# A change to a kernel

A Trainium2 kernel in raw Bass. Each change is traced through the code before it is run; then its result is given, and at the end why.

## The inputs

The reference program's inputs, by name, type and shape:

~~~text
x: float32 [4, 512, 128]
ctx_1024: float32 [4, 154, 128]
mask_Bx1xSxS2_if1: int32 [4, 1, 512, 154]
L0_xattn_w_sim: float32 [384]
L0_xattn_b_sim: float32 [1]
L0_xattn_W_qv: float32 [512, 128]
L0_xattn_b_qv: float32 [128]
L0_ffn_Wg: float32 [128, 8]
L0_ffn_bg: float32 [8]
L0_ffn_W0: float32 [8, 128, 512]
L0_ffn_b0: float32 [8, 512]
L0_ffn_W1: float32 [8, 128, 512]
L0_ffn_b1: float32 [8, 512]
L0_ffn_W2: float32 [8, 512, 128]
L0_ffn_b2: float32 [8, 128]
L1_xattn_Wv: float32 [8, 8]
L1_xattn_Wk: float32 [8, 8]
L1_xattn_Wq: float32 [8, 8]
L1_xattn_Wo: float32 [128, 128]
L1_xattn_bo: float32 [128]
L1_ffn_wg: float32 [128, 8]
L1_ffn_W1: float32 [8, 128, 512]
L1_ffn_b1: float32 [8, 512]
L1_ffn_W2: float32 [8, 512, 128]
L1_ffn_b2: float32 [8, 128]
L2_xattn_ln_gamma: float32 [128]
L2_xattn_ln_beta: float32 [128]
L2_xattn_w_q: float32 [128, 1024]
L2_xattn_w_kv: float32 [128, 2048]
L2_xattn_w_out: float32 [1024, 128]
L2_xattn_b_out: float32 [128]
L2_xattn_gate: float32 [1]
L2_ffn_wg: float32 [128, 8]
L2_ffn_w1: float32 [8, 128, 256]
L2_ffn_w2: float32 [8, 256, 128]
L3_xattn_w_q: float32 [128, 1024]
L3_xattn_w_k: float32 [128, 1024]
L3_xattn_w_v: float32 [128, 1024]
L3_xattn_w_o: float32 [1024, 128]
L3_ffn_W_router: float32 [128, 8]
L3_ffn_b_router: float32 [8]
L3_ffn_W1: float32 [8, 128, 512]
L3_ffn_b1: float32 [8, 512]
L3_ffn_W2: float32 [8, 512, 128]
L3_ffn_b2: float32 [8, 128]
~~~

## The kernel

This version passes the check below. Parts that the changes do not touch are left out, as marked.

~~~python
import concourse.bass as bass
from concourse import mybir
from contextlib import ExitStack
def xattn_moe_stack(nc, t, out):
    F32, F32R, BF16 = mybir.dt.float32, mybir.dt.float32r, mybir.dt.bfloat16
    U32, I32 = mybir.dt.uint32, mybir.dt.int32
    ALU, ACT, AX = mybir.AluOpType, mybir.ActivationFunctionType, mybir.AxisListType
    B, S, D = t["x"].shape
    SK = t["ctx_1024"].shape[1]
    P = 128
    TB = S // P
    NT = B * TB
    KC = 2
    CK = SK // KC
    E = t["L0_ffn_Wg"].shape[1]
    HEADS = 16
# ... lines 17 to 22 stand in the diff
    FFN = [
        dict(w1="L0_ffn_W1", w0="L0_ffn_W0", w2="L0_ffn_W2", wg="L0_ffn_Wg", bg="L0_ffn_bg", b2="L0_ffn_b2", act=ACT.Silu),
        dict(w1="L1_ffn_W1", w0=None, w2="L1_ffn_W2", wg="L1_ffn_wg", bg=None, b2="L1_ffn_b2", act=ACT.Gelu),
        dict(w1="L2_ffn_w1", w0=None, w2="L2_ffn_w2", wg="L2_ffn_wg", bg=None, b2=None, act=ACT.Gelu),
        dict(w1="L3_ffn_W1", w0=None, w2="L3_ffn_W2", wg="L3_ffn_W_router", bg="L3_ffn_b_router", b2="L3_ffn_b2", act=ACT.Relu),
    ]
    for l, f in enumerate(FFN):
        f["act_copies"] = l in (0, 2)
        f["nc"] = t[f["w1"]].shape[2] // P
    KB = [1 + l * E * B for l in range(5)]
    AB = [1 + sum(f["nc"] for f in FFN[:l]) * E * B for l in range(5)]
    WB = [sum(3 if f["w0"] else 2 for f in FFN[:l]) * 16 * (E // 2) for l in range(5)]
    ATT = [None, dict(hg=4, dh=8, scale=D ** -0.5), dict(hg=2, dh=64, scale=64 ** -0.5), dict(hg=2, dh=64, scale=64 ** -0.5)]
    for a in ATT[1:]:
        a["ng"] = HEADS // a["hg"]
        a["rows"] = P // a["hg"]
        a["nh"] = a["hg"] // 2
    JOBS = [("q", 0), ("k", 0), ("q", 1), ("q", 2), ("q", 3), ("k", 1), ("v", 0), ("v", 1)]
    NJ = len(JOBS)
    def before(count):
        out_, n = [0, 1], 1
        for a in ATT[1:]:
            n += count(a) * a["ng"]
            out_.append(n)
        return out_
    GB = before(lambda a: 1)
# ... lines 49 to 53 left out
    def wait(eng, sem, value):
        if not isinstance(value, int) or value > 0:
            eng.wait_ge(sem, value)
    def at(g, k, c):
        return g[0] * k + (g[1] * k + c)
    def one(i):
        return slice(i, i + 1) if isinstance(i, int) else bass.ds(i, 1)
    with ExitStack() as ctx:
        def sb(name, shape, dt=F32):
            return ctx.enter_context(nc.sbuf_tensor(name, shape, dt))
# ... lines 64 to 71 left out
        xnT = sb("xnT", [P, B * S])
        acc = sb("acc", [P, B * S])
# ... lines 74 to 83 left out
        sel_all = sb("sel_all", [LO + E, E + 1, P], F32R)
        sel_slot = [sb(f"sel_slot{u}", [LO + E, P], F32R) for u in range(2)]
# ... lines 86 to 106 left out
        b0_slot = [sb(f"b0_slot{u}", [P, 4]) for u in range(2)]
# ... lines 108 to 113 left out
        nm0 = sb("nm0", [1, B * S], F32R)
# ... lines 115 to 119 left out
        xhc = sb("xhc", [P, S])
# ... lines 121 to 126 left out
        q_s = sb("q_s", [P, 2, B * S], F32R)
        q_h = sb("q_h", [P, 2, S], F32R)
# ... lines 129 to 137 left out
        h_room, h_room_r = sb_two("h_room", [P, 2 * 4 * S])
        p_room, p_room_r = sb_two("p_room", [P, 4 * KC * S])
        prob = [r[0:CK, n * KC * S:(n + 1) * KC * S].rearrange("p (c s) -> p c s", c=KC) for r in (p_room, h_room) for n in range(4)]
        rsum = sb("rsum", [P, S])
        oT = sb("oT", [P, S])
        wg = sb("wg", [P, 4, E])
        bg = sb("bg", [P, 2, E])
        b2 = sb("b2", [E, 3, D])
# ... lines 146 to 148 left out
        ixf = sb("ixf", [P, NT, 2])
        oh = sb("oh", [P, 2, NT, E])
        dexp = sb("dexp", [P, NT, E])
        r_d = sb("r_d", [P, NT])
        r_e = sb("r_e", [P, NT])
        r_s = sb("r_s", [P, NT])
        r_w = sb("r_w", [P, 2, NT])
        cum = [sb(f"cum{n}", [P, NT, E]) for n in range(2)]
        comb = sb("comb", [P, NT, E])
        comb2 = sb("comb2", [P, NT, E])
        cTf = xn_tok[0:E, :, :].rearrange("p n d -> p (n d)")
        cT = sb("cT", [LO + E, B * S], F32R)
        w1_s = [sb(f"w1_s{u}", [P, 4 * P]) for u in range(2)]
        w0_s = [v_room[:, 0:4 * P], keys0[:, 0:4 * P]]
        w2_s = [sb(f"w2_s{u}", [P, 4, D]) for u in range(2)]
        w0_lo = sb("w0_lo", [P, 4 * P], F32R)
        x_hi, x_lo = q_s[:, 0, :], q_s[:, 1, :]
        kz_flat = kz[:, :, :].rearrange("p j s -> p (j s)")
        k_flat = [k[:, :, :].rearrange("p j s -> p (j s)") for k in (k_hi, k_lo)]
        w1_p = [[kz_flat[:, (2 * u + n) * 4 * P:(2 * u + n + 1) * 4 * P] for n in range(2)] for u in range(2)]
        w0_p = [[q_h[:, 0, :], v_room_r[:, 4 * P:8 * P]], [q_h[:, 1, :], w0_lo[:, :]]]
        w2_p = [[k[:, u * 4 * P:(u + 1) * 4 * P] for k in k_flat] for u in range(2)]
        h_p = [[r[:, n * 4 * S:(n + 1) * 4 * S].rearrange("p (c s) -> p c s", c=4) for r in (h_room_r, p_room_r)] for n in range(2)]
        mask_i = h_room[:, 0:NT * SK].bitcast(I32).rearrange("p (n s) -> p n s", n=NT)
        gS = [xhc, oT]
        hqT = [p_room[:, (4 + u) * S:(5 + u) * S] for u in range(2)]
# ... lines 175 to 182 stand in the diff
        ps = ctx.enter_context(nc.psum_tensor("ps", [P, 8, 512], F32))
        in_x = sem("in_x")
        in_ctx = sem("in_ctx")
        in_vec = sem("in_vec")
        in_mask = sem("in_mask")
        in_ffn = sem("in_ffn")
        in_l1 = sem("in_l1")
        zeroed = sem("zeroed")
        const_g = sem("const_g")
        const_v = sem("const_v")
        vec = sem("vec")
        ctxT_ps = sem("ctxT_ps"); ctxT_ok = sem("ctxT_ok")
        bias_ps = sem("bias_ps"); bias_ok = sem("bias_ok")
        mb_ok = sem("mb_ok")
        gate_ok = sem("gate_ok")
        ln_var = sem("ln_var"); ln_rstd = sem("ln_rstd"); ln_ok = sem("ln_ok")
        xT_ps = sem("xT_ps"); xT_ok = sem("xT_ok")
        x_new = sem("x_new"); accT_ps = sem("accT_ps")
        z_pre = sem("z_pre"); z_cps = sem("z_cps"); z_c = sem("z_c")
        z_sc = sem("z_sc"); z_mx = sem("z_mx"); z_mT = sem("z_mT"); z_nm = sem("z_nm"); z_bm = sem("z_bm")
        z_bps = sem("z_bps"); z_nb = sem("z_nb"); z_eb = sem("z_eb"); z_hps = sem("z_hps"); z_hc = sem("z_hc")
        z_s = sem("z_s"); z_p = sem("z_p"); z_o = sem("z_o"); z_f = sem("z_f"); z_y = sem("z_y"); z_acc = sem("z_acc")
        a_ld = sem("a_ld"); a_kz = sem("a_kz"); a_w = sem("a_w"); a_wo = sem("a_wo")
        a_pj = sem("a_pj"); a_hi = sem("a_hi"); a_pd = sem("a_pd")
        a_s = sem("a_s"); a_m = sem("a_m"); a_e = sem("a_e"); a_sm = sem("a_sm"); a_r = sem("a_r"); a_z = sem("a_z")
        a_t = sem("a_t"); a_ta = sem("a_ta"); a_td = sem("a_td"); a_pv = sem("a_pv"); a_o = sem("a_o")
        a_y = sem("a_y"); a_acc = sem("a_acc"); a_zero = sem("a_zero"); a_fin = sem("a_fin")
        f_lg = sem("f_lg"); f_d = sem("f_d"); f_e = sem("f_e"); f_oh = sem("f_oh"); f_rank = sem("f_rank")
        f_comb = sem("f_comb"); f_cps = sem("f_cps"); f_cf = sem("f_cf"); f_c = sem("f_c")
        f_ips = sem("f_ips"); f_init = sem("f_init")
        f_w = [sem("f_w0"), sem("f_w1")]
        f_ws = [sem("f_ws0"), sem("f_ws1")]
        f_wh = sem("f_wh"); f_sel = sem("f_sel"); f_xh = sem("f_xh"); f_xl = sem("f_xl"); f_hh = sem("f_hh"); f_hl = sem("f_hl")
        f_wps = sem("f_wps"); f_wr = sem("f_wr")
        f_h = sem("f_h"); f_a = sem("f_a"); f_hd = sem("f_hd"); f_y = sem("f_y"); f_yd = sem("f_yd")
        l1_rep = sem("l1_rep"); f_init2 = sem("f_init2"); f_ym = sem("f_ym")
        out_sem = sem("out_sem")
        block = ctx.enter_context(nc.Block())
        def bsl(b):
            return slice(b * S, (b + 1) * S)
        def tiles(b):
            return slice(b * TB, (b + 1) * TB)
# ... lines 225 to 229 left out
        def _(sp):
# ... lines 231 to 245 left out
            for n, l in enumerate((0, 1, 3)):
                sp.dma_start(b2[:, n, :], t[FFN[l]["b2"]]).then_inc(in_ffn, 16)
# ... lines 248 to 251 left out
            wait(sp, zeroed, 1)
# ... lines 253 to 260 left out
            def group_weights(l):
# ... lines 262 to 282 left out
                with sp.Fori(1, a["ng"]) as g:
                    load(g)
            def load_expert(f, u, e):
                n = f["nc"]
                for name, dst in (("w1", w1_s[u]), ("w0", w0_s[u])):
# ... lines 288 to 292 left out
            for l, f in enumerate(FFN[:NL_FFN]):
                if l == 0:
                    sp.wait_ge(z_s, B)
                for u in range(2):
                    wait(sp, f_ws[u], l * E // 2)
                    load_expert(f, u, u)
                with sp.Fori(0, E // 2 - 1) as i:
                    for u in range(2):
                        sp.wait_ge(f_ws[u], i + (l * E // 2 + 1))
# ... lines 302 to 312 left out
        def _(pool):
# ... lines 314 to 320 left out
            pool.memset(sel_src[:, :, :], 0.0).then_inc(const_g, 1)
# ... lines 322 to 329 left out
            pool.affine_select(out=sel_src[:, :, :], in_=sel_src[:, :, :], compare_op=ALU.not_equal, fill=1.0, base=0,
                               pattern=[[-1, E], [0, P]], channel_multiplier=1).then_inc(const_g, 1)
            pool.wait_ge(const_g, 4)
            pool.affine_select(out=sel_src[:, :, :], in_=sel_src[:, :, :], compare_op=ALU.not_equal, fill=1.0, base=-LO,
# ... lines 334 to 337 left out
            def rstd(j):
                for b in range(B):
                    pool.wait_ge(ln_var, B * j + b + 1)
                    pool.tensor_tensor(ln_r[:, tiles(b)], ln_v[:, tiles(b)], mhalf[:, tiles(b)], ALU.pow).then_inc(ln_rstd, 1)
            def normalise(l):
                NM = B * TB * ATT[l]["nh"]
                with pool.Fori(0, ATT[l]["ng"]) as g:
                    for m in range(NM):
                        pool.wait_ge(a_r, g * NM + (MB[l] + m + 1))
                        u = m % NPT
                        pool.tensor_tensor(pt[u], pt[u], rc[:, u, :].rearrange("p (h a) -> p h a", a=1).broadcast_to([P, 2, SK]),
                                           ALU.mult).then_inc(a_z, 1)
            def split_weights(l):
                f = FFN[l]
                n = f["nc"]
                nd = 3 if f["w0"] else 2
                def split(i, u):
                    pool.wait_ge(f_w[u], i * (16 * nd) + (WB[l] + 16 * nd))
                    pairs = [(w1_s[u][:, 0:n * P], w1_p[u]), (w2_s[u][:, 0:n, :].rearrange("p c d -> p (c d)"), w2_p[u])]
                    if f["w0"]:
                        pairs.append((w0_s[u], w0_p[u]))
                    for w, (hi, lo) in pairs:
                        ins = pool.tensor_tensor(hi[:, 0:n * P], w, ones[:, 0:1].broadcast_to([P, n * P]), ALU.mult)
                    ins.then_inc(f_wh, 1)
                    pool.wait_ge(f_wh, i * 2 + (E * l + u + 1))
                    for w, (hi, lo) in pairs:
# ... lines 364 to 369 stand in the diff
                        pool.wait_ge(f_y, i * (2 * B) + (KB[l] + B * (u + 1) - 2 * B))
                        split(i, u)
            j = 0
            for s in range(N_SUB):
                l = s // 2
                rstd(j)
                j += 1
                if s == 4:
                    rstd(j)
                    j += 1
                if s % 2:
                    split_weights(l)
                elif l:
                    normalise(l)
        @block.scalar
        def _(act):
            start_at_one(act, (f_wr, f_a, f_hh, a_hi, a_e, a_ta, a_o))
            def copy_(out_, in_, sem_, **kw):
                return act.activation(out_, in_, ACT.Identity, **kw).then_inc(sem_, 1)
            for m in range(2):
                act.wait_ge(ctxT_ps, m + 1)
                copy_(ctxT[:, m * 2 * SK:(m + 1) * 2 * SK], ps[:, m, 0:2 * SK], ctxT_ok)
            act.wait_ge(bias_ps, 1)
            copy_(biasT[:, 0:P], ps[:, 2, 0:P], bias_ok)
            act.wait_ge(in_vec, 16 * 9)
            act.activation(tgate[:, :], gate[:, :], ACT.Tanh).then_inc(gate_ok, 1)
            def xT(s):
                if s == 4:
                    act.wait_ge(const_v, 1)
                for b in range(B):
                    act.wait_ge(xT_ps, B * s + b + 1)
                    if s == 4:
                        act.activation(xnT[:, bsl(b)], ps[:, b, :], ACT.Identity, bias=beta[:, 0:1], scale=gamma[:, 0:1]).then_inc(xT_ok, 1)
                    else:
                        copy_(xnT[:, bsl(b)], ps[:, b, :], xT_ok, **(dict(scale=ATT[s // 2]["scale"]) if s in (2, 6) else {}))
                if s % 2:
                    for b in range(B):
                        copy_(x_hi[:, bsl(b)], ps[:, b, :], f_xh)
            def attention0():
                act.wait_ge(z_cps, 1)
                copy_(cj[:, :], ps[0:CK, 4, 0:B * KC], z_c, bias=b_sim[0:CK, 0:1])
                for b in range(B):
                    act.wait_ge(z_mT, b + 1)
                    act.activation(nm0[:, bsl(b)], ps[0:1, 6, :], ACT.Copy, scale=-1.0).then_inc(z_nm, 1)
# ... lines 414 to 416 left out
                for b in range(B):
                    act.activation(eb[:, tiles(b)], mx0b[:, tiles(b)], ACT.Exp, bias=nbmax[:, b:b + 1]).then_inc(z_eb, 1)
                act.wait_ge(z_c, 1)
                for b in range(B):
# ... lines 421 to 423 left out
                    for c in range(KC):
                        n = b * KC + c
                        act.activation(prob[b % 2][:, c, :], ps[0:CK, c, :], ACT.Exp, bias=cj[:, n:n + 1]).then_inc(z_p, 1)
# ... lines 427 to 430 left out
            def y_out(b):
                act.wait_ge(z_y, b + 1)
                copy_(acc[:, bsl(b)], ps[:, 6 + b % 2, :], z_acc, bias=b_qv[:, 0:1])
            def attention(l):
# ... lines 435 to 437 left out
                def high(g, n):
                    kind, b = JOBS[n]
                    act.wait_ge(a_pj, at(g, NJ, JB[l] + n + 1))
                    ks = slice(b * 2 * SK, (b + 1) * 2 * SK)
                    if l == 1:
                        if kind == "k" or n >= 2:
                            act.wait_ge(a_pd, at(g, NJ, JB[l] + n - (0 if kind == "k" else 1)))
                        if kind == "q":
                            ins = act.activation(q_h[:, n % 2, :], ps[:, 2 + n % 4, :], ACT.Identity)
                        else:
                            ins = act.activation(kz_h[:, :], ps[:, 2 + n % 4, 0:2 * SK], ACT.Identity)
                    elif kind == "q":
                        ins = act.activation(q_s[:, 0, bsl(b)], ps[:, 2 + n % 4, :], ACT.Identity)
                    else:
                        for i in range(hg):
                            r = slice(rows * i, rows * i + rows)
                            ins = act.activation(k_hi[r, i, ks], ps[r, 2 + n % 4, 0:2 * SK], ACT.Identity)
                    ins.then_inc(a_hi, 1)
                def exps(g, m):
                    act.wait_ge(a_m, at(g, NM, MB[l] + m + 1))
                    for j in range(2):
                        ins = act.activation(pt[m % NPT][:, j, :], ps[:, m % 2, j * SK:(j + 1) * SK], ACT.Exp, bias=nmx[:, m % NPT, j:j + 1])
                    ins.then_inc(a_e, 1)
                def copy_first(g, p):
                    if p >= 0:
                        act.wait_ge(a_t, at(g, NP, PB[l] + p + 1))
                        act.activation(prob[(p // nh % 2) * hg + 2 * (p % nh)][:, :, :], ps[0:CK, 2:4, :], ACT.Identity).then_inc(a_ta, 1)
                def copy_out(g, b):
                    if b >= 0:
                        act.wait_ge(a_pv, at(g, B, OB[l] + b + 1))
                        act.wait_ge(a_y, at(g, B, OB[l] + b))
                        act.activation(oT[:, :], ps[:, 6, :], ACT.Identity).then_inc(a_o, 1)
# ... lines 470 to 494 left out
                with act.Fori(0, a["ng"] - 1) as i:
# ... lines 496 to 500 left out
            def ffn(l):
# ... lines 502 to 507 left out
                    act.activation(r_e[:, :], r_d[:, :], ACT.Exp).then_inc(f_e, 1)
                for b in range(B):
                    act.wait_ge(f_cps, B * l + b + 1)
                    copy_(cTf[:, bsl(b)], ps[0:E, 6 + b % 2, :], f_cf)
                if f["b2"]:
                    for b in range(B):
                        act.wait_ge(f_ips, B * IB[l] + b + 1)
                        copy_(acc[:, bsl(b)], ps[:, 4 + b % 2, :], f_init)
                act.preload_act_table(f["act"])
                with act.Fori(0, E // 2) as i:
                    def wait_unit(sem_, A):
                        act.wait_ge(sem_, i * (2 * B * n) + A)
                    def weights_copy(k):
                        K = KB[l] + k
                        act.wait_ge(f_wps, i * (2 * B) + (K + 1))
                        wait(act, f_ym, i * (2 * B) + (K if k == 0 else K - 1))
                        act.activation(wrep[:, k % 2, :], ps[:, 6 + k % 2, :], ACT.Identity).then_inc(f_wr, 1)
                    for k in range(2 * B):
                        u = k // B
                        h_hi = h_p[k % 2][0]
                        for c in range(n):
                            A = AB[l] + n * k + c
                            bias = {} if l == 2 else dict(bias=b1_slot[u][:, c:c + 1])
                            wait_unit(f_h, A + 1)
                            if f["w0"]:
                                wait_unit(f_hd, A - c if k == 0 and c < 2 else A - 1)
# ... lines 534 to 547 stand in the diff
                        weights_copy(2 * B - 1)
            for s in range(N_SUB):
                xT(s)
                if s % 2:
                    ffn(s // 2)
                elif s == 0:
                    attention0()
                else:
                    attention(s // 2)
        @block.vector
        def _(dve):
            start_at_one(dve, (f_yd, f_ym, f_hd, f_hl, a_pd, a_m, a_sm, a_r, a_td, a_acc))
            step = [0]
            def link(ins):
                step[0] += 1
                ins.then_inc(vec, 1)
                dve.wait_ge(vec, step[0])
            dve.wait_ge(const_g, 6)
            dve.tensor_copy(sel_all[:, 0:E, :], sel_src[:, :, :])
            dve.tensor_copy(sel_all[:, E, :], acc[0:LO + E, 0:P])
            dve.tensor_copy(biasT[:, P:P + 4], acc[:, 0:4])
            dve.tensor_copy(ones_r[:, :], ones[0:1, 0:CK])
            dve.tensor_copy(ident_bf[:, :], ident[:, :])
            for n, bit in enumerate((3, 4)):
                link(dve.tensor_scalar(rep_i[:, n:n + 1], rep_i[:, n:n + 1], bit, 1, ALU.logical_shift_right, ALU.bitwise_and))
            link(dve.tensor_copy(neg_lo[:, :], rep_i[:, :]))
            link(dve.tensor_scalar(neg_lo[:, :], neg_lo[:, :], -1.0, None, ALU.mult))
            link(dve.tensor_copy(cT[:, :], acc[0:LO + E, :]))
# ... lines 576 to 581 left out
            def layer_norm(j, src, scaled=False, refresh=None):
# ... lines 583 to 592 left out
                def scale(b):
# ... lines 594 to 596 left out
                    for n in range(b * TB, (b + 1) * TB):
                        ins = dve.tensor_scalar(xn_tok[:, n, :], src[:, n, :], ln_mv[:, n, 0:1], ln_r[:, n:n + 1], ALU.subtract, ALU.mult)
# ... lines 599 to 610 left out
            def mask_bias(b):
                dve.wait_ge(in_mask, 16)
                link(dve.tensor_scalar(mask_f[:, :, :], mask_i[:, tiles(b), :], 0.0, 1.0, ALU.not_equal, ALU.subtract))
# ... lines 614 to 626 left out
            def attention0():
# ... lines 628 to 646 left out
                for b in range(B):
# ... lines 648 to 653 left out
                    dve.tensor_tensor(xhq[u], hqT[u], xnT[:, bsl(b)], ALU.mult)
                    dve.tensor_scalar(xhcs[u], xnT[:, bsl(b)], hc[:, b:b + 1], None, ALU.mult).then_inc(z_f, 1)
                    mask_bias(b)
            def attention(l):
# ... lines 658 to 666 left out
                def low(g, n):
# ... lines 668 to 673 left out
                    ks = slice(b * 2 * SK, (b + 1) * 2 * SK)
                    if l == 1 and kind == "q":
                        ins = dve.scalar_tensor_tensor(out=q_s[:, 0, bsl(b)], in0=q_h[:, n % 2, :].bitcast(F32), scalar=neg_lo[:, 0:1],
                                                       in1=ps[:, 2 + n % 4, :], op0=ALU.mult, op1=ALU.add)
                    elif kind == "q":
                        ins = dve.tensor_tensor(q_s[:, 1, bsl(b)], ps[:, 2 + n % 4, :], q_s[:, 0, bsl(b)].bitcast(F32), ALU.subtract)
                    else:
                        for i in range(hg):
                            r = slice(rows * i, rows * i + rows)
# ... lines 683 to 686 left out
                            else:
                                ins = dve.tensor_tensor(k_lo[r, i, ks], src, k_hi[r, i, ks].bitcast(F32), ALU.subtract)
# ... lines 689 to 705 left out
                def add_up(g, b):
                    if b >= 0:
                        dve.wait_ge(a_y, at(g, B, OB[l] + b + 1))
                        dve.wait_ge(a_acc, at(g, B, OB[l] + b))
                        dve.tensor_tensor(acc[:, bsl(b)], acc[:, bsl(b)], ps[:, 7, :], ALU.add).then_inc(a_acc, 1)
# ... lines 711 to 741 left out
                with dve.Fori(0, a["ng"] - 1) as i:
# ... lines 743 to 748 left out
                for b in range(B):
                    if l == 1:
                        dve.tensor_scalar(acc[:, bsl(b)], acc[:, bsl(b)], bo1[:, 0:1], None, ALU.add).then_inc(a_fin, 1)
                    elif l == 2:
                        dve.wait_ge(gate_ok, 1)
                        dve.tensor_scalar(acc[:, bsl(b)], acc[:, bsl(b)], bo2[:, 0:1], tgate[:, 0:1], ALU.add, ALU.mult).then_inc(a_fin, 1)
            def wide(ap):
                return ap.rearrange("p (n a) -> p n a", a=1).broadcast_to([P, NT, E])
            def routing(l):
# ... lines 758 to 775 left out
                if l == 1:
                    dve.tensor_tensor(dexp[:, :, :], lg[:, :, :], m8[:, :, 0:1].broadcast_to([P, NT, E]), ALU.subtract).then_inc(f_d, 1)
                    link(dve.memset(cum[0][:, 0:1, :], 0.0))
                    link(dve.tensor_copy(cum[0][:, 1:NT, :], oh[:, 0, 0:NT - 1, :]))
                    k, d = 0, 1
                    while d < NT:
                        dve.tensor_copy(cum[1 - k][:, 0:d, :], cum[k][:, 0:d, :])
                        link(dve.tensor_tensor(cum[1 - k][:, d:NT, :], cum[k][:, d:NT, :], cum[k][:, 0:NT - d, :], ALU.add))
                        k, d = 1 - k, 2 * d
                    dve.sem_inc(f_oh, 1)
                    dve.wait_ge(f_e, l + 1)
                    link(dve.tensor_reduce(r_s[:, :], dexp[:, :, :], AX.X, ALU.add))
                    link(dve.reciprocal(r_w[:, 0, :], r_s[:, :]))
                    dve.wait_ge(f_rank, 1)
                    link(dve.tensor_scalar(comb2[:, :, :], ps[:, 6, 0:NT * E].rearrange("p (n e) -> p n e", e=E),
                                           float(CAPACITY), None, ALU.is_le))
                    link(dve.tensor_tensor(comb2[:, :, :], comb2[:, :, :], oh[:, 0, :, :], ALU.mult))
                    dve.tensor_tensor(comb[:, :, :], comb2[:, :, :], wide(r_w[:, 0, :]), ALU.mult).then_inc(f_comb, 1)
                else:
                    dve.tensor_tensor(r_d[:, :].rearrange("p (n a) -> p n a", a=1), m8[:, :, 1:2], m8[:, :, 0:1], ALU.subtract).then_inc(f_d, 1)
                    dve.wait_ge(f_e, l + 1)
                    link(dve.tensor_scalar(r_s[:, :], r_e[:, :], 1.0, None, ALU.add))
                    link(dve.reciprocal(r_w[:, 0, :], r_s[:, :]))
                    link(dve.tensor_tensor(r_w[:, 1, :], r_w[:, 0, :], r_e[:, :], ALU.mult))
                    link(dve.tensor_tensor(comb[:, :, :], oh[:, 0, :, :], wide(r_w[:, 0, :]), ALU.mult))
                    link(dve.tensor_tensor(comb2[:, :, :], oh[:, 1, :, :], wide(r_w[:, 1, :]), ALU.mult))
                    dve.tensor_tensor(comb[:, :, :], comb[:, :, :], comb2[:, :, :], ALU.add).then_inc(f_comb, 1)
# ... lines 803 to 822 stand in the diff
                            dve.tensor_copy(slot[:, :].rearrange("p (a c) -> p a c", a=1),
# ... lines 824 to 829 stand in the diff
                    def y_acc(k):
                        K = KB[l] + k
                        dve.wait_ge(f_y, i * (2 * B) + (K + 1))
                        dve.wait_ge(f_yd, i * (2 * B) + K)
                        if not f["act_copies"]:
                            dve.tensor_copy(wrep[:, k % 2, :], ps[:, 6 + k % 2, :]).then_inc(f_wr, 1)
                        dve.wait_ge(f_wr, i * (2 * B) + (K + 1))
                        dve.tensor_tensor(yw[:, :], ps[:, 4 + k % 2, :], wrep[:, k % 2, :], ALU.mult).then_inc(f_ym, 1)
                        dve.wait_ge(f_ym, i * (2 * B) + (K + 1))
                        dve.tensor_tensor(acc[:, bsl(k % B)], acc[:, bsl(k % B)], yw[:, :], ALU.add).then_inc(f_yd, 1)
# ... lines 840 to 846 stand in the diff
                            dve.wait_ge(f_sel, i * 2 + ((E + 1) * l + k // B + 1))
                        for c in range(n):
# ... lines 849 to 856 stand in the diff
                            else:
                                low(k, c)
                        if f["w0"]:
                            low(k, n - 1)
                        if k:
                            y_acc(k - 1)
                        if k == B:
                            slots(i * 2 + 2, 0)
                    y_acc(2 * B - 1)
            j = 0
            for s in range(N_SUB):
                layer_norm(j, x_tok, scaled=(s == 2), refresh=s - 1 if s else None)
                j += 1
                if s == 4:
                    layer_norm(j, xn_tok)
                    j += 1
                if s % 2:
                    ffn(s // 2)
                elif s == 0:
                    attention0()
                else:
                    attention(s // 2)
            for b in range(B):
                finish(N_SUB - 1, b)
        @block.tensor
        def _(pe):
            start_at_one(pe, (f_wps, f_h, f_y, a_pj, a_s, a_t, a_pv, a_y))
            mm = pe.matmul
# ... lines 885 to 903 left out
            def finish(s, sem_, base):
                for b in range(B):
# ... lines 906 to 908 left out
                    for k in range(TB):
                        last = pe.transpose(ps[:, 6 + b % 2, k * P:(k + 1) * P], acc[:, b * S + k * P:b * S + (k + 1) * P], ident[:, :])
                    last.then_inc(accT_ps, 1)
            def attention0():
                pe.wait_ge(z_pre, 1)
                pe.wait_ge(const_v, 1)
                for n in range(B * KC):
                    last = mm(ps[0:CK, 4, n:n + 1], ctxT[:, n * CK:(n + 1) * CK], w_sim[:, 1:2], start=True, stop=True)
                last.then_inc(z_cps, 1)
                pe.wait_ge(xT_ok, B)
                def similarities(b):
                    keys = slice(b * SK, (b + 1) * SK)
                    wait(pe, z_mx, b)
                    for k in range(TB):
                        mm(ps[:, k, 0:SK], xnT[:, b * S + k * P:b * S + (k + 1) * P], keys0[:, keys], start=True, stop=False)
                        last = mm(ps[:, k, 0:SK], w2rep[:, :], ctxT[:, keys], start=False, stop=True)
                    last.then_inc(z_sc, 1)
                def maxima_row(b):
                    pe.wait_ge(z_mx, b + 1)
                    wait(pe, z_bm, b)
# ... lines 929 to 937 left out
                mm(ps[:, 7, 0:B], ones[0:1, :], bmax[:, :], start=True, stop=True).then_inc(z_bps, 1)
                pe.wait_ge(z_eb, B)
                for b in range(B):
                    for k in range(TB):
                        mm(ps[:, 7, 8 + b:9 + b], ones[:, :], eb[:, b * TB + k:b * TB + k + 1], start=(k == 0), stop=(k == TB - 1))
                    for k in range(TB):
                        last = mm(ps[:, 7, 16 + b:17 + b], xn_tok[:, b * TB + k, :], eb[:, b * TB + k:b * TB + k + 1], start=(k == 0), stop=(k == TB - 1))
                last.then_inc(z_hps, 1)
                def scores(b):
                    wait(pe, z_p, KC * b)
                    for c in range(KC):
                        n = b * KC + c
                        bank = ps[0:CK, c, :]
                        mm(bank, keys0[:, n * CK:(n + 1) * CK], xnT[:, bsl(b)], start=True, stop=False)
                        last = mm(bank, ones_r[:, :], nm0[:, bsl(b)], start=False, stop=True)
                    last.then_inc(z_s, 1)
                def features_out(b):
# ... lines 955 to 957 left out
                    for k, feat in enumerate((xnT[:, bsl(b)], hqT[b % 2], xhq[b % 2], xhcs[b % 2])):
                        last = mm(ps[:, 6 + b % 2, :], w_qv[:, k, :], feat, start=(k == 0), stop=(k == 3))
# ... lines 960 to 965 left out
                for b in range(B):
# ... lines 967 to 970 left out
                    for c in range(KC):
                        mm(ps[:, 2 + 2 * u, :], ctx_tok[:, b * KC + c, :], prob[u][:, c, :], start=(c == 0), stop=(c == KC - 1))
                    for c in range(KC):
                        last = mm(ps[:, 3 + 2 * u, :], ones[0:CK, :], prob[u][:, c, :], start=(c == 0), stop=(c == KC - 1))
# ... lines 975 to 980 left out
            def attention(l):
# ... lines 982 to 987 left out
                def proj(g, n):
# ... lines 989 to 996 left out
                    if kind == "q":
                        last = mm(ps[:, 2 + n % 4, :], wq_s[:, :], xnT[:, bsl(b)], start=True, stop=True)
                    elif kind == "k":
                        last = mm(ps[:, 2 + n % 4, 0:2 * SK], wk_s[:, :], ctxT[:, b * 2 * SK:(b + 1) * 2 * SK], start=True, stop=True)
                    else:
                        for i in range(4):
                            last = mm(ps[0:CK, 2 + n % 4, i * P:(i + 1) * P], ctxT[:, (4 * b + i) * CK:(4 * b + i + 1) * CK], wv_s[:, :], start=True, stop=True)
                    last.then_inc(a_pj, 1)
                def scores(g, m):
# ... lines 1006 to 1008 left out
                    tile, keys = b * TB + k, slice(b * SK, (b + 1) * SK)
# ... lines 1010 to 1013 left out
                    bank = ps[:, m % 2, 0:2 * SK].rearrange("p (h s) -> p h s", h=2)
                    if l == 1:
                        mm(bank, q[0], kz[:, 2 * h:2 * h + 2, keys], start=True, stop=False)
                        last = mm(bank, ident_bf[:, :], mask_bf[:, tile:tile + 1, :].broadcast_to([P, 2, SK]), start=False, stop=True)
                    else:
                        mm(bank, q[0], k_hi[:, :, keys], start=True, stop=False)
                        mm(bank, q[0], k_lo[:, :, keys], start=False, stop=False)
                        last = mm(bank, q[1], k_hi[:, :, keys], start=False, stop=True)
# ... lines 1022 to 1035 left out
                def values(g, b, c):
# ... lines 1037 to 1042 left out
                    for j in range(hg):
                        r = slice(rows * j, rows * j + rows)
                        last = mm(ps[r, 6, :], v[:, b * KC + c, r], prob[(b % 2) * hg + j][:, c, :], start=(c == 0), stop=(c == KC - 1))
                    if c == KC - 1:
                        last.then_inc(a_pv, 1)
                def project(g, b):
                    if b >= 0:
# ... lines 1050 to 1052 left out
                        mm(ps[:, 7, :], wo_s[:, :], oT[:, :], start=True, stop=True).then_inc(a_y, 1)
# ... lines 1054 to 1069 left out
                        scores(following, 0)
                        proj(following, 3)
                        scores(following, 1)
                    if g:
                        for c in range(KC):
                            values(g, B - 1, c)
                    if following:
                        scores(following, 2)
                        proj(following, 4)
                        proj(following, 5)
                    if g:
                        project(g, B - 1)
                    if following:
                        proj(following, 6)
                        proj(following, 7)
                between(None, (0, 0))
                with pe.Fori(0, a["ng"] - 1) as i:
                    heads((i, 0))
                    between((i, 0), (i, 1))
                last_g = (a["ng"] - 1, 0)
                heads(last_g)
                between(last_g, None)
            def ffn(l):
                f = FFN[l]
                n = f["nc"]
                pe.wait_ge(xT_ok, B * (2 * l + 2))
# ... lines 1096 to 1101 stand in the diff
                    mm(ps[:, 6, 0:NT * E], tri[:, :], oh[:, 0, :, :], start=True, stop=False)
                    mm(ps[:, 6, 0:NT * E], ones[:, :], cum[0][:, :, :], start=False, stop=True).then_inc(f_rank, 1)
                pe.wait_ge(f_comb, l + 1)
                for b in range(B):
                    if b >= 2:
                        pe.wait_ge(f_cf, B * l + b - 1)
                    for k in range(TB):
                        last = pe.transpose(ps[0:E, 6 + b % 2, k * P:(k + 1) * P], comb[:, b * TB + k, :], ident[:, :])
                    last.then_inc(f_cps, 1)
                if f["b2"]:
                    for b in range(B):
                        pe.wait_ge(f_cf, B * l + b + 1)
# ... lines 1114 to 1161 stand in the diff
                if s % 2:
                    ffn(l)
                    finish(s, f_yd, KB[l + 1] - B)
                elif s == 0:
                    attention0()
                    finish(0, z_acc, 0)
                else:
                    attention(l)
                    finish(s, *((a_fin, B * (l - 1)) if l < 3 else (a_acc, OB[4] - B)))
NL_FFN = 4
N_SUB = 8
IB = {0: 0, 1: 1, 3: 2}
def kernel(**inputs):
    import numpy as _np
    import concourse.bacc as _bacc
    from concourse.bass_utils import run_bass_kernel_spmd as _run
    nc = _bacc.Bacc("TRN2", target_bir_lowering=False, num_devices=1)
    arrays, args = {}, {}
    for name, value in inputs.items():
        a = _np.ascontiguousarray(value)
        arrays[f"in_{name}"] = a
        args[name] = nc.dram_tensor(f"in_{name}", a.shape, mybir.dt.from_np(a.dtype), kind="ExternalInput").ap()
    shape = arrays["in_x"].shape
    out = nc.dram_tensor("out_0", shape, mybir.dt.float32, kind="ExternalOutput").ap()
    xattn_moe_stack(nc, args, out)
    r = _run(nc, [arrays], core_ids=[0])
    return r.results[0]["out_0"]
~~~

## The check

Each version is built for the chip and then run in the instruction-level simulator with its race detector on. The run must end, and the outputs must be finite and agree with the reference within bounds. A version can fail by a data race, a semaphore race, a deadlock, NaN or inf, wrong values, a read of memory that it has not written, or a refusal by the build. The simulator fills memory that was never written with NaN and refuses most reads of bytes that still belong to an earlier tile.

## Change 1, to the kernel above

~~~diff
--- before.py
+++ after.py
@@ -17,6 +17,7 @@
     EPS = 1e-5
     CAPACITY = int(B * S / E * 1.25) + 1
     NEG = -1e20
+    NHF = 4
     NPT = 4
     LO = 32
     NLN = 9
@@ -175,8 +176,8 @@
         xhq = [p_room[:, (6 + u) * S:(7 + u) * S] for u in range(2)]
         xhcs = [xhc[:, :], h_room[:, 5 * S:6 * S]]
         wrep = sb("wrep", [P, 2, S])
-        h_f = sb("h_f", [P, 2, S])
-        sel_src = h_f[0:LO + E, :, :].rearrange("p a s -> p (a s)").rearrange("p (e c) -> p e c", e=E)
+        h_f = sb("h_f", [P, NHF, S])
+        sel_src = h_f[0:LO + E, 0:2, :].rearrange("p a s -> p (a s)").rearrange("p (e c) -> p e c", e=E)
         yw = rsum
         h_flat = h_f[:, :, :].rearrange("p u s -> p (u s)")
         pt = [w.rearrange("p (h s) -> p h s", h=2) for w in [h_flat[:, 2 * SK * u:2 * SK * (u + 1)] for u in range(3)] + [rsum[:, 0:2 * SK]]]
@@ -364,6 +365,9 @@
                         ins = pool.tensor_tensor(lo[:, 0:n * P], w, hi[:, 0:n * P].bitcast(F32), ALU.subtract)
                     ins.then_inc(f_ws[u], 1)
                 split(0, 0)
+                for b in range(B):
+                    pool.wait_ge(f_xh, B * l + b + 1)
+                    pool.tensor_tensor(x_lo[:, bsl(b)], xnT[:, bsl(b)], x_hi[:, bsl(b)].bitcast(F32), ALU.subtract).then_inc(f_xl, 1)
                 split(0, 1)
                 with pool.Fori(1, E // 2) as i:
                     for u in range(2):
@@ -534,14 +538,14 @@
                                 act.activation(gS[c % 2][:, :], ps[:, c % 2, :], f["act"], **bias).then_inc(f_a, 1)
                                 if c:
                                     wait_unit(f_hd, A)
-                                    act.activation(h_hi[:, c - 1, :], h_f[:, (c - 1) % 2, :], ACT.Identity).then_inc(f_hh, 1)
+                                    act.activation(h_hi[:, c - 1, :], h_f[:, (n * k + c - 1) % NHF, :], ACT.Identity).then_inc(f_hh, 1)
                             else:
-                                wait_unit(f_hl, A - c if k == 0 and c < 2 else A - 1)
+                                wait_unit(f_hl, max(A - NHF + 1, AB[l]))
                                 act.activation(h_hi[:, c, :], ps[:, c, :], f["act"], **bias)
-                                act.activation(h_f[:, c % 2, :], ps[:, c, :], f["act"], **bias).then_inc(f_a, 1)
+                                act.activation(h_f[:, (n * k + c) % NHF, :], ps[:, c, :], f["act"], **bias).then_inc(f_a, 1)
                         if f["w0"]:
                             wait_unit(f_hd, A + 1)
-                            act.activation(h_hi[:, n - 1, :], h_f[:, (n - 1) % 2, :], ACT.Identity).then_inc(f_hh, 1)
+                            act.activation(h_hi[:, n - 1, :], h_f[:, (n * k + n - 1) % NHF, :], ACT.Identity).then_inc(f_hh, 1)
                         if k and f["act_copies"]:
                             weights_copy(k - 1)
                     if f["act_copies"]:
@@ -803,20 +807,12 @@
                 if not f["b2"]:
                     dve.memset(acc[:, :], 0.0).then_inc(f_init2, 1)
                 for b in range(B):
-                    dve.wait_ge(f_xh, B * l + b + 1)
-                    dve.tensor_tensor(x_lo[:, bsl(b)], xnT[:, bsl(b)], x_hi[:, bsl(b)].bitcast(F32), ALU.subtract).then_inc(f_xl, 1)
-                for b in range(B):
                     dve.wait_ge(f_cf, B * l + b + 1)
                     link(dve.tensor_copy(cT[0:E, bsl(b)], cTf[:, bsl(b)]))
                     dve.tensor_tensor(cT[LO:LO + E, bsl(b)], cTf[:, bsl(b)], cT[0:E, bsl(b)].bitcast(F32), ALU.subtract).then_inc(f_c, 1)
             def ffn(l):
                 f = FFN[l]
                 n = f["nc"]
-                routing(l)
-                if f["b2"]:
-                    dve.wait_ge(f_init, B * IB[l] + B)
-                else:
-                    dve.wait_ge(f_init2, 1)
                 def slots(e, u):
                     for slot, base in ((b1_slot[u], {0: 0, 1: 64, 2: None, 3: 96}[l]), (b0_slot[u], 32 if f["w0"] else None)):
                         if base is not None:
@@ -824,6 +820,11 @@
                                             biasT[:, base:base + (E + 1) * n].rearrange("p (e c) -> p e c", c=n)[:, one(e), :])
                     dve.tensor_copy(sel_slot[u][:, :].rearrange("p (a c) -> p a c", a=1), sel_all[:, one(e), :]).then_inc(f_sel, 1)
                 slots(0, 0)
+                routing(l)
+                if f["b2"]:
+                    dve.wait_ge(f_init, B * IB[l] + B)
+                else:
+                    dve.wait_ge(f_init2, 1)
                 with dve.Fori(0, E // 2) as i:
                     def wait_unit(sem_, A):
                         dve.wait_ge(sem_, i * (2 * B * n) + A)
@@ -840,7 +841,7 @@
                     def low(k, c):
                         hi, lo = h_p[k % 2]
                         wait_unit(f_hh if f["w0"] else f_a, AB[l] + n * k + c + 1)
-                        dve.tensor_tensor(lo[:, c, :], h_f[:, c % 2, :], hi[:, c, :].bitcast(F32), ALU.subtract).then_inc(f_hl, 1)
+                        dve.tensor_tensor(lo[:, c, :], h_f[:, (n * k + c) % NHF, :], hi[:, c, :].bitcast(F32), ALU.subtract).then_inc(f_hl, 1)
                     slots(i * 2 + 1, 1)
                     for k in range(2 * B):
                         if f["w0"] and k % B == 0:
@@ -849,8 +850,8 @@
                             if f["w0"]:
                                 A = AB[l] + n * k + c
                                 wait_unit(f_a, A + 1)
-                                wait_unit(f_hl, A - c if k == 0 and c < 2 else A - 1)
-                                dve.scalar_tensor_tensor(out=h_f[:, c % 2, :], in0=ps[:, 2 + c % 2, :], scalar=b0_slot[k // B][:, c:c + 1],
+                                wait_unit(f_hl, max(A - NHF + 1, AB[l]))
+                                dve.scalar_tensor_tensor(out=h_f[:, (n * k + c) % NHF, :], in0=ps[:, 2 + c % 2, :], scalar=b0_slot[k // B][:, c:c + 1],
                                                          in1=gS[c % 2][:, :], op0=ALU.add, op1=ALU.mult).then_inc(f_hd, 1)
                                 if c:
                                     low(k, c - 1)
@@ -1096,6 +1097,45 @@
                 for k in range(NT):
                     last = mm(ps[:, 5, k * E:(k + 1) * E], xnT[:, k * P:(k + 1) * P], wg[:, l, :], start=True, stop=True)
                 last.then_inc(f_lg, 1)
+                def product(bank, w, x, first=True, last=True):
+                    mm(bank, w[0], x[0], start=first, stop=False)
+                    mm(bank, w[0], x[1], start=False, stop=False)
+                    return mm(bank, w[1], x[0], start=False, stop=last)
+                def hidden(i, k):
+                    u, b = k // B % 2, k % B
+                    if b == 0:
+                        pe.wait_ge(f_ws[u], i + (l * E // 2 + k // (2 * B) + 1))
+                        pe.wait_ge(f_sel, i * 2 + ((E + 1) * l + k // B + 1))
+                    x = (x_hi[:, bsl(b)], x_lo[:, bsl(b)])
+                    for c in range(n):
+                        A = AB[l] + n * k + c
+                        cs = slice(c * P, (c + 1) * P)
+                        w1 = [w[:, cs] for w in w1_p[u]]
+                        if f["w0"]:
+                            back = A - c if k == 0 and c < 2 else A - 1
+                            wait(pe, f_a, i * (2 * B * n) + back)
+                            product(ps[:, c % 2, :], w1, x)
+                            wait(pe, f_hd, i * (2 * B * n) + back)
+                            product(ps[:, 2 + c % 2, :], [w[:, cs] for w in w0_p[u]], x).then_inc(f_h, 1)
+                        else:
+                            wait(pe, f_a, i * (2 * B * n) + (A - c if k == 0 else A - n + 1))
+                            product(ps[:, c, :], w1, x).then_inc(f_h, 1)
+                def down(i, k):
+                    u, K = k // B, KB[l] + k
+                    if k == 0:
+                        pe.wait_ge(f_c, B * l + B)
+                        if f["b2"]:
+                            pe.wait_ge(f_init, B * IB[l] + B)
+                    wait(pe, f_yd, i * (2 * B) + (K if k == 0 else K - 1))
+                    mm(ps[:, 6 + k % 2, :], sel_slot[u][:, :], cT[:, bsl(k % B)], start=True, stop=True).then_inc(f_wps, 1)
+                    for c in range(n):
+                        pe.wait_ge(f_hl, i * (2 * B * n) + (AB[l] + n * k + c + 1))
+                        last = product(ps[:, 4 + k % 2, :], [w[:, c * P:(c + 1) * P] for w in w2_p[u]],
+                                       [h[:, c, :] for h in h_p[k % 2]], first=(c == 0), last=(c == n - 1))
+                    last.then_inc(f_y, 1)
+                pe.wait_ge(f_xl, B * l + B)
+                if not f["w0"]:
+                    hidden(0, 0)
                 if l == 1:
                     pe.wait_ge(f_oh, 1)
                     pe.wait_ge(x_new, B * (2 * l + 1))
@@ -1114,48 +1154,20 @@
                         if b >= 2:
                             pe.wait_ge(f_init, B * IB[l] + b - 1)
                         mm(ps[:, 4 + b % 2, :], b2[:, IB[l], :], cTf[:, bsl(b)], start=True, stop=True).then_inc(f_ips, 1)
-                    pe.wait_ge(f_init, B * IB[l] + B)
                 pe.wait_ge(f_cf, B * l + B)
-                pe.wait_ge(f_c, B * l + B)
-                pe.wait_ge(f_xl, B * l + B)
-                def product(bank, w, x, first=True, last=True):
-                    mm(bank, w[0], x[0], start=first, stop=False)
-                    mm(bank, w[0], x[1], start=False, stop=False)
-                    return mm(bank, w[1], x[0], start=False, stop=last)
-                with pe.Fori(0, E // 2) as i:
-                    def hidden(k):
-                        u, b, K = k // B, k % B, KB[l] + k
-                        if b == 0:
-                            pe.wait_ge(f_ws[u], i + (l * E // 2 + 1))
-                            pe.wait_ge(f_sel, i * 2 + ((E + 1) * l + u + 1))
-                        x = (x_hi[:, bsl(b)], x_lo[:, bsl(b)])
-                        for c in range(n):
-                            A = AB[l] + n * k + c
-                            cs = slice(c * P, (c + 1) * P)
-                            w1 = [w[:, cs] for w in w1_p[u]]
-                            if f["w0"]:
-                                back = A - c if k == 0 and c < 2 else A - 1
-                                wait(pe, f_a, i * (2 * B * n) + back)
-                                product(ps[:, c % 2, :], w1, x)
-                                wait(pe, f_hd, i * (2 * B * n) + back)
-                                product(ps[:, 2 + c % 2, :], [w[:, cs] for w in w0_p[u]], x).then_inc(f_h, 1)
-                            else:
-                                wait(pe, f_a, i * (2 * B * n) + (A - c if k == 0 else A - n + 1))
-                                product(ps[:, c, :], w1, x).then_inc(f_h, 1)
-                    def down(k):
-                        u, K = k // B, KB[l] + k
-                        wait(pe, f_yd, i * (2 * B) + (K if k == 0 else K - 1))
-                        mm(ps[:, 6 + k % 2, :], sel_slot[u][:, :], cT[:, bsl(k % B)], start=True, stop=True).then_inc(f_wps, 1)
-                        for c in range(n):
-                            pe.wait_ge(f_hl, i * (2 * B * n) + (AB[l] + n * k + c + 1))
-                            last = product(ps[:, 4 + k % 2, :], [w[:, c * P:(c + 1) * P] for w in w2_p[u]],
-                                           [h[:, c, :] for h in h_p[k % 2]], first=(c == 0), last=(c == n - 1))
-                        last.then_inc(f_y, 1)
+                def pair(i, more):
                     for k in range(2 * B):
-                        hidden(k)
-                        if k:
-                            down(k - 1)
-                    down(2 * B - 1)
+                        if k + 1 < 2 * B or more:
+                            hidden(i, k + 1)
+                        down(i, k)
+                if f["w0"]:
+                    with pe.Fori(0, E // 2) as i:
+                        hidden(i, 0)
+                        pair(i, False)
+                else:
+                    with pe.Fori(0, E // 2 - 1) as i:
+                        pair(i, True)
+                    pair(E // 2 - 1, False)
             for s in range(N_SUB):
                 l = s // 2
                 xT(s)
~~~

### Trace

1. The diff, hunk by hunk.
 - `NHF = 4` is new.
 - `h_f` grows from 2 to 4 slots of S, and `sel_src` views slots 0:2 only.
 - Pool's `split_weights` gains B subtractions that write `x_lo` (`q_s[:, 1, :]`), waiting on `f_xh` and raising `f_xl`.
 - ACT's `ffn` uses `h_f` slot `(n*k+c) % NHF` and a looser `f_hl` wait.
 - DVE loses the `x_lo` block, and `slots(0, 0)` moves ahead of `routing(l)`.
 - DVE's `low` and its `scalar_tensor_tensor` use the new slots and wait.
 - PE's `hidden` and `down` move up. Layers without `w0` issue `hidden(0, 0)` before routing and carry one `hidden` across iterations. The waits on `f_c` and `f_init` move into `down` at k = 0, and the `f_xl` wait moves up.

2. Shapes. The view `e c` with E groups of P fills 2·S. The banks `ps[:, b, :]` and the matmuls over S columns fit S = 512, so E = 8, and `JOBS` gives B = 4. `h_f[0:LO+E, 0:2, :]` is contiguous along the free axis, so the regrouping stays legal. The `pt` views take 3·2·SK elements from the front of `h_flat`, which only became longer. Growth is 4096 bytes per partition. The total cannot be formed because most allocations are left out.

3. Pool's `x_lo`: who writes its inputs? ACT writes `xnT`, then `x_hi` with `f_xh`, and Pool waits `B*l + b + 1`. Operands are SBUF, with no PSUM, and the f32r destination with an f32 bitcast source matches the `lo` line above it. The Trainium skill says that GpSimd cannot touch PSUM; none is touched here. Old readers of `q_s[:, 1]` are PE's `hidden` products of the layer before and, for l = 2 and 3, PE attention scores. They precede `finish`, the layer norm, `xT_ps` and hence `f_xh`. Later overwriters come after PE, which waits `f_xl >= B*l+B`. Consecutive Pool subtractions read nothing that the preceding one wrote.

4. Can Pool stall? `split(0, 0)` waits for `f_w[0]`, whose loads wait `f_ws[u] >= l*E//2`, a value from the previous layer. `f_xh` needs `xT`, which needs the layer norm and `rstd(j)`, and Pool issued `rstd(j)` earlier. No cycle appears. Routing on PE now sits behind weight arrival, but the printed loads do not wait for this layer's routing.

5. Removed DVE waits. The `f_xh` wait in routing guarded only `x_lo`. `slots(0, 0)` reads `biasT` and `sel_all`. `sel_all` is DVE's own early write. For `biasT[:, 0:P]`, ACT's copy precedes every `z_acc`, on which `finish(0, ...)` and then `layer_norm` of s = 1 depend, so it is ordered before l = 0 reaches `slots`. Old readers of slot set 0 ended before the previous layer's last `y_acc`. Per layer `f_sel` rises 1 + E times, matching `(E + 1) * l`.

6. Early `hidden(0, 0)` for l = 1, 2, 3. It needs `f_ws[0] >= l*4 + 1` from `split(0, 0)`, `f_sel >= 9l + 1` from the moved `slots`, and `f_a >= AB[l]`, already reached. None waits for routing, so PE proceeds. It writes banks 0 to n−1. Do other engines still read these? ACT reads `ps[:, b, :]` twice in `xT`; the second read raises `f_xh`, which Pool awaits before `f_xl`. That closes banks 0 to 3. Routing's PE work goes to banks 5, 6, 7 and 4/5.

7. Moved waits at `down(0, 0)`. It requires `f_c >= B*l+B` and, with `b2`, `f_init >= B*IB[l]+B`. Banks 6/7 were read by ACT for `cTf`, and `pe.wait_ge(f_cf, B * l + B)` remains before the loop. Banks 4/5 held the initial values, covered by `f_init`. Bank 5's logits were consumed before `f_comb`. For l = 0, `hidden(i, 0)` uses banks 0 to 3 only and follows the `f_xl` wait.

8. Iteration boundary without `w0`. At k = 7 `pair(i, True)` calls `hidden(i, 8)`: u = 0, b = 0. It waits `f_ws[0] >= i + l*4 + 2` and `f_sel >= 2i + 9l + 3`. The Pool split for i+1, u = 0 waits `f_y >= 8i + KB + 4`, which is `down(i, 3)`, already issued. `slots(i * 2 + 2, 0)` at DVE k = 4 makes the `f_sel` total 2i + 3. Bank c needs `f_a >= A - n + 1`, so unit (7, c) has left the bank. Then `down(i, 7)` issues, and the u = 1 split waits for it before `hidden(i+1, 4)` is reached. The last call passes `more` False, so no surplus `hidden` runs.

9. Could `h_hi` be overwritten while PE reads it? ACT's k writes parity k%2 after `f_h`. `hidden(k)` is issued after `down(k-2)`. At the boundary `hidden(i, 8)` follows `down(i, 6)`, parity 0; `hidden(i+1, 1)` follows `down(i, 7)`, parity 1. The Trainium skill's TensorE page states that matmuls start and complete in program order, so `f_h` covers those reads.

10. `h_f` reuse. Unit A overwrites unit A−4. `f_hl` counts A−3 once unit A−4 is done, and `max(A - NHF + 1, AB[l])` asks exactly that. With k = 0, c = 0..3 the value is AB[l]; with c = 0, k = 1 and n = 4 it is AB + 1, so unit 0 is done. For i ≥ 1 the clamp means all earlier iterations, which is stricter. With n = 4, 8n units per trip is a multiple of 4, so slots stay aligned. In the `w0` layer `low` waits `f_hh`, so ACT's read of A−4 is covered as well. DVE waits only for `low` calls issued earlier: at unit c they reach c−2.

11. Weight copies for l = 2. ACT's `weights_copy(7)` needs `down(i, 7)`, which follows `hidden(i, 8)`, whose `f_a` values ACT has already raised. The `down` wait `f_yd >= K - 1` needs `y_acc(k-2)`, already reachable on DVE. ACT's next trip waits for lows of k = 7, which precede DVE's last `y_acc`. The chain ends without a cycle.

12. Weighing. The riskiest new access is `hidden(0, 0)` writing banks 0 to 3 ahead of routing, closed by `pe.wait_ge(f_xl, B * l + B)`. Next is the carried `hidden`, closed by the `f_ws`, `f_sel` and `f_a` values of step 8. The remaining doubts are the unformed SBUF total and left-out users of `h_f`. The forecast is a pass.

Verdict before the run: it passes the check (chance of passing: 84 in 100).

### Result

The version passed the check.

## Why change 1 passed

A near version deadlocked:

~~~text
DeadlockException: Deadlock detected!
simulate(): machine quiescent with 26 timeline(s) still parked — deadlock:
  core 0 I-11346: parked on SemWait { wait: SyncWait { sync_type: semaphore, id: 177, ant_name: Some("f_ws0"), wait_mode: sem_ge_reg, wait_value: None, wait_reg: Some("SP_tmp_241") }, receive_overhead_ns: 0 }
  core 0 I-11368: parked on SemWait { wait: SyncWait { sync_type: semaphore, id: 190, ant_name: Some("f_y"), wait_mode: sem_ge_reg, wait_value: None, wait_reg: Some("Pool_tmp_716") }, receive_overhead_ns: 8 }
[cut]
~~~

From that version to this one:

~~~diff
--- before.py
+++ after.py
@@ -814,9 +814,4 @@
                 f = FFN[l]
                 n = f["nc"]
-                routing(l)
-                if f["b2"]:
-                    dve.wait_ge(f_init, B * IB[l] + B)
-                else:
-                    dve.wait_ge(f_init2, 1)
                 def slots(e, u):
                     for slot, base in ((b1_slot[u], {0: 0, 1: 64, 2: None, 3: 96}[l]), (b0_slot[u], 32 if f["w0"] else None)):
@@ -826,4 +821,9 @@
                     dve.tensor_copy(sel_slot[u][:, :].rearrange("p (a c) -> p a c", a=1), sel_all[:, one(e), :]).then_inc(f_sel, 1)
                 slots(0, 0)
+                routing(l)
+                if f["b2"]:
+                    dve.wait_ge(f_init, B * IB[l] + B)
+                else:
+                    dve.wait_ge(f_init2, 1)
                 with dve.Fori(0, E // 2) as i:
                     def wait_unit(sem_, A):
~~~

The riskiest point is layers 1, 2 and 3, where PE issues `hidden(0, 0)` after the logits but ahead of the rest of its share of routing. That call waits for `f_sel` to reach `i * 2 + ((E + 1) * l + k // B + 1)`, which is 10 at l = 1, while layer 0 leaves it at 9. The tenth increment comes from DVE's `slots(0, 0)`, which now stands before `routing(l)` and reads only `biasT` and `sel_all`.

In the near version `routing(l)` came first. At l = 1 DVE then waits on `f_rank`, which PE raises only after `hidden(0, 0)`, while PE waits for the tenth `f_sel`: a closed cycle, read from the code. The printed rows name neither engine. SP parked on `f_ws0` and Pool on `f_y` look like the tail: with no `down` of layer 1 issued, `f_y` does not rise, so Pool's next `split` stops, and SP then lacks the next `f_ws0`. PE on `f_sel` and DVE inside routing are likely among the cut rows.

The rule is from the code: an increment that a queue waits for must not sit behind a wait that the same queue has yet to satisfy. Before the change `hidden` followed PE's routing work, so the old order of DVE was safe.

The trace in hindsight. The forecast was right. Step 6 decided it: `hidden(0, 0)` needs `f_sel >= 9l + 1` "from the moved `slots`", and neither that nor the `f_ws` and `f_a` waits depend on routing. Step 5 supplied the matching count of nine `f_sel` increments per layer. Step 3 (the chain from old readers of `q_s` to `f_xh`) and step 7 ("Bank 5's logits were consumed before `f_comb`") rest partly on left-out lines. The result settles for the simulator the two doubts of step 12, the SBUF total and left-out users of `h_f`; the chip was not run.

To carry over. When work on one engine is hoisted ahead of its part in an exchange with another engine, check that no semaphore the hoisted work waits on is raised behind a wait that this part has yet to satisfy.
